# A change to a kernel

A Trainium2 kernel in Tile for eight cores. Each change is traced through the code before it is run; then its result is given, and at the end why.

## The inputs

From the reference program:

~~~python
kernel_name = 'mk_decoder_postln_d1_seqx_r4_000eb5'
~~~

The reference program's inputs, by name, type and shape, before any split over the cores:

~~~text
x: bfloat16 [1, 2048, 256]
ctx_1024: bfloat16 [1, 1601, 256]
L0_attn_Wq: bfloat16 [256, 512]
L0_attn_Wk: bfloat16 [256, 512]
L0_attn_Wv: bfloat16 [256, 512]
L0_attn_Wo: bfloat16 [512, 256]
L0_attn_bo: bfloat16 [256]
L0_xattn_Wq: bfloat16 [256, 256]
L0_xattn_bq: bfloat16 [256]
L0_xattn_Wk: bfloat16 [256, 256]
L0_xattn_bk: bfloat16 [256]
L0_xattn_Wv: bfloat16 [256, 256]
L0_xattn_bv: bfloat16 [256]
L0_xattn_Wo: bfloat16 [256, 256]
L0_xattn_bo: bfloat16 [256]
L0_ffn_gate_w: bfloat16 [16, 256]
L0_ffn_w1: bfloat16 [16, 128, 256]
L0_ffn_w3: bfloat16 [16, 128, 256]
L0_ffn_w2: bfloat16 [16, 256, 128]
L0_ffn_sw1: bfloat16 [128, 256]
L0_ffn_sw3: bfloat16 [128, 256]
L0_ffn_sw2: bfloat16 [256, 128]
~~~

## The kernel

This version passes the check below. Parts that the changes do not touch are left out, as marked.

~~~python
from concourse import bass, mybir
from concourse.masks import make_identity
BF = mybir.dt.bfloat16
F16 = mybir.dt.float16
F32 = mybir.dt.float32
I32 = mybir.dt.int32
ALU = mybir.AluOpType
ACT = mybir.ActivationFunctionType
AX = mybir.AxisListType
ENG = mybir.EngineType
GROUPS = [list(range(8))]
P = 128
NH = 16
HD = 16
NK = 1601
NCH = 13
EPS = 1e-5
SAFE_LO = 1e-25
SAFE_HI = 1e25
def input_shard_spec():
    c = ("core_a", "core_b", "hbm")
    return {
        "x": (None, c, None),
        "L0_ffn_w1": (c, None, None),
        "L0_ffn_w3": (c, None, None),
        "L0_ffn_w2": (c, None, None),
        "L0_attn_Wo": (("core_a", "core_b"), "hbm"),
    }
def kernel(tc, ins, outs):
# ... lines 30 to 40 left out
    ):
        def big(name):
            return ps_s.tile([P, 1024], F32, name=name, tag="s")
        def misc(name, shape=(P, 512), dt=F32):
            return ps_m.tile(list(shape), dt, name=name, tag="m")
        def sb(name, shape, dt):
            return cst.tile(list(shape), dt, name=name)
# ... lines 48 to 67 left out
        def wload(eng, dst, key):
            eng.dma_start(out=dst[:], in_=ins[key].rearrange("(a p) f -> p a f", p=P))
# ... lines 70 to 101 left out
        KVW = 2 * 192 + 2 * NH * 17
# ... lines 103 to 123 left out
        nc.vector.tensor_copy(ident16[:], ident[:])
        identf = sb("identf", [P, P], F32)
        def layernorm_tail(st, rs):
            mv = wk.tile([P, 2], F32, name="mv", tag="mv")
            y = wk.tile([P, 1], F32, name="y", tag="y")
            hv = wk.tile([P, 1], F32, name="hv", tag="hv")
            nc.vector.bn_aggr(mv[rs, :], st[rs, :])
            nc.vector.tensor_scalar(hv[rs, :], mv[rs, 1:2], EPS, None, ALU.add)
            nc.gpsimd.tensor_tensor(y[rs, :], hv[rs, :], mhalf[rs, 0:1], ALU.pow)
            return mv, y
        def layernorm_parts(src, rs):
            st = wk.tile([P, 6], F32, name="st", tag="st")
            nc.vector.bn_stats(st[rs, :], src)
            return layernorm_tail(st, rs)
        man = tc.manual_schedule(engines={ENG.PE, ENG.Activation, ENG.DVE, ENG.SP, ENG.Pool})
        man.__enter__()
        pw = big("pwarm")
        for _ in range(6):
            nc.tensor.matmul(pw[:, 0:512], warm[:, 0:P], warm[:], start=True, stop=True)
        xT = sb("xT", [P, 2, 256], BF)
        pt = misc("pxT", (P, 2, 256), BF)
# ... lines 145 to 150 left out
        vv = sb("vv", [P, 2, 512], F16)
        pk = big("pk")
        pv = big("pv")
        for dst, w in ((pk, wak), (pv, wav)):
            for t in range(2):
# ... lines 156 to 163 left out
        KTL = sb("KTL", [P, 2, 65], F16)
# ... lines 165 to 169 left out
        pcs = [ps_o.tile([P, 260], F32, name="pcA", tag="o"), ps_y.tile([P, 260], F32, name="pcB", tag="y")]
# ... lines 171 to 200 left out
        KVg = cst.tile([P, 8, KVW], F16, name="KVg", tag="KVg")
        KTg = KVg[:, :, 0:384].rearrange("p r (h f) -> p r h f", h=2)
        vg = KVg[:, :, 384:KVW].rearrange("p r (u h e) -> p r u h e", u=2, h=NH)
        eq = cst.tile([P, 2, 512], F32, name="eq", tag="eq")
        qn = sb("qn", [P, 2, 512], F16)
        qT = sb("qT", [P, 4, 256], F16)
        NDEN = 49
        den = sb("den", [P, NDEN], F32)
        sq = den[:, 0:16].rearrange("p (t h) -> p t h", t=2)
        rq = sb("rq", [P, 2, 8], F32)
        pq = big("pq")
        for t in range(2):
            for a in range(2):
# ... lines 214 to 216 left out
        def eqv(t):
            return eq[:, t, :].rearrange("p (h d) -> p h d", h=8)
        def qsum(t):
            nc.vector.tensor_reduce(sq[:, t, :], eqv(t), AX.X, ALU.add)
            nc.vector.reciprocal(rq[:, t, :], sq[:, t, :])
        def qmul(t):
            nc.vector.tensor_tensor(qn[:, t, :].rearrange("p (h d) -> p h d", h=8), eqv(t),
                                    rq[:, t, :].unsqueeze(2).to_broadcast([P, 8, 64]), ALU.mult)
        def qtrans(t):
            pt = misc("pqT", (P, 4, P), F16)
            for j in range(4):
                nc.tensor.transpose(pt[:, j, :], qn[:, t, j * P:(j + 1) * P], ident16[:])
            nc.scalar.copy(qT[:, :, t * P:(t + 1) * P], pt[:])
# ... lines 230 to 246 left out
        rs = sb("rs", [P, 1], F32)
# ... lines 248 to 253 left out
        for h in range(2):
            hs = slice(h * 64, h * 64 + 64)
            nc.tensor.matmul(pG[hs, 0:P], cs[hs, 0:64], wos32[hs, :], start=True, stop=True)
        nc.vector.tensor_scalar(g16[:], pG[:, 0:P], rs[:], 0.125, ALU.mult, ALU.mult)
        Gall = sb("Gall", [P, 8, P], F16)
# ... lines 259 to 273 left out
        KB = sb("KB", [P, 2, 4, P], F16)
        vB = sb("vB", [P, 4, NH, 17], F16)
        def warmup(tile, c, w=512):
            for _ in range(c):
                nc.tensor.matmul(tile[:, 0:w], warm[:, 0:P], warm[:, 0:w], start=True, stop=True)
        pwd = big("pwarm2")
        ptl = misc("ptl", (P, 2, P), BF)
        for a in range(2):
# ... lines 282 to 288 left out
        for t in range(2):
            pa = (ps_o, ps_y)[t].tile([P, 256], F32, name="pa%d" % t, tag="oy"[t])
            nc.tensor.matmul(pa[:], ident[:], xs[:, t, :], start=True, stop=False)
            nc.tensor.matmul(pa[:], ones[0:1, :], bob[0:1, :], start=False, stop=False)
            pas.append(pa)
        qtrans(1)
        x1 = sb("x1", [P, 2, 256], F32)
        x16 = sb("x16", [P, 2, 256], F16)
        x1T = sb("x1T", [P, 2, 2, P], F16)
        QT = sb("QT", [P, 2, 2, P], F16)
        Qm = cst.tile([P, 4, 2, 8, 64], F16, name="Qm", tag="Qm")
        def attn1(t):
            for j in range(4):
                nc.tensor.matmul(pas[t][:], qT[:, j, t * P:(t + 1) * P],
                                 Gall[:, 2 * j:2 * j + 2, :].rearrange("p r f -> p (r f)"), start=False, stop=j == 3)
        def post1c(t):
            pt = misc("px1T", (P, 2, P), F16)
            for a in range(2):
                nc.tensor.transpose(pt[:, a, :], x16[:, t, a * P:(a + 1) * P], ident16[:])
            nc.vector.tensor_copy(x1T[:, t, :, :], pt[:])
        def qproj(t):
            pq = misc("pQT")
            for hf in range(2):
                for a in range(2):
                    nc.tensor.matmul(pq[:, hf * P:(hf + 1) * P], wxq[:, a, hf * P:(hf + 1) * P], x1T[:, t, a, :], start=a == 0, stop=a == 1)
            for hf in range(2):
                nc.vector.tensor_scalar(QT[:, t, hf, :], pq[:, hf * P:(hf + 1) * P], biasf[:, 0, hf:hf + 1], None, ALU.add)
        def qmask(i, eng):
            t, u = divmod(i, 2)
            for hf in range(2):
                eng.tensor_tensor(Qm[:, i, hf, :, :], mask[:], QT[:, t, hf, u * 64:(u + 1) * 64].unsqueeze(1).to_broadcast([P, 8, 64]), ALU.mult)
        def xapply(t, mv, y):
            nc.vector.tensor_scalar(x1[:, t, :], pas[t][:], mv[:, 0:1], y[:], ALU.subtract, ALU.mult)
            nc.gpsimd.tensor_tensor(x1[:, t, :], x1[:, t, :], crb[:], ALU.add)
        attn1(0)
        attn1(1)
# ... lines 325 to 338 left out
        nc.vector.tensor_tensor(crow[:], pr[0:1, 0:256], bxo[:], ALU.add)
        warmup(pwd, 5)
        nc.vector.tensor_scalar(x16[:, 0, :], pas[0][:], mva[:, 0:1], ya[:], ALU.subtract, ALU.mult)
        post1c(0)
# ... lines 343 to 353 left out
        prb = misc("prb")
        nc.tensor.matmul(prb[:, 0:256], ones[0:1, :], crow[:], start=True, stop=True)
        nc.scalar.copy(crb[:], prb[:, 0:256])
        xapply(0, mva, ya)
# ... lines 358 to 368 left out
        def prep_gen():
# ... lines 370 to 382 left out
            yield
            nc.vector.tensor_copy(identf[:], ident[:])
            pt = misc("pg", (P, 2, 16), BF)
            for a in range(2):
# ... lines 387 to 390 left out
            yield
            with tc.collective(replica_groups=GROUPS, shared_outs=[xwall[:]], sems=1) as cc:
                (recv,) = cc.sems
                cc.remote_dma_broadcast_einops(xwall[:], xw[:], remote_sem=recv, repeat="R p f -> S p R f")
                cc.wait_inc(recv, 16, acquire=[xwall[:]])
        ob = sb("ob", [P, 2, 256], F16)
        S2 = den[:, 16:48].rearrange("p (i h) -> p i h", i=4)
        def extract(i, acc):
            t, u = divmod(i, 2)
            us = slice(u * 64, u * 64 + 64)
            rc = S2[:, i, :]
            nc.vector.reciprocal(rc[0:64, :], acc[0:64, :, 16])
            nc.vector.reciprocal(rc[64:128, :], acc[64:128, :, 33])
            obv = ob[:, t, :].rearrange("p (j h d) -> p j h d", h=2, d=HD)
            for h in range(2):
                hs = slice(h * 64, h * 64 + 64)
                nc.vector.tensor_tensor(obv[us, :, h, :], acc[hs, :, 17 * h:17 * h + 16],
                                        rc[hs, :].unsqueeze(2).to_broadcast([64, 8, HD]), ALU.mult)
        yfree = {"free": True}
        uses = []
        def wt(e):
            return wall[:, e // 2, (e % 2) * 768:(e % 2) * 768 + 768] if e < 16 else wsh[:, :]
        def spare(name, shape=(P, 512), dt=F32):
            if yfree["free"]:
                return ps_y.tile(list(shape), dt, name=name, tag="y")
            return misc(name, shape, dt)
        def moe_gen(t, p0, p1, name, sink, ne=2, state=None):
            rs = slice(p0, p1)
            n = p1 - p0
            state = {} if state is None else state
            yield
            pt = spare("poT", (P, 2, n), F16)
            for a in range(2):
                nc.tensor.transpose(pt[:, a, :], ob[rs, t, a * P:(a + 1) * P], ident16[rs, rs])
            obT = wk.tile([P, 2, n], F16, name="obT" + name, tag="obT")
            nc.vector.tensor_copy(obT[:], pt[:])
            yield
            yield
            pa = spare("pa2")
            for a in range(2):
                nc.tensor.matmul(pa[rs, 0:256], obT[:, a, :], wxo[:, a, :], start=a == 0, stop=a == 1)
            r2 = wk.tile([P, 256], F32, name="r2", tag="r" + name)
            nc.vector.tensor_tensor(r2[rs, :], pa[rs, 0:256], x1[rs, t, :], ALU.add)
            mv, y = layernorm_parts(r2[rs, :], rs)
            yield
            yield
            yield
            yield
            x2 = wk.tile([P, 256], F32, name="x2", tag="x2")
            nc.vector.tensor_scalar(x2[rs, :], r2[rs, :], mv[rs, 0:1], y[rs, :], ALU.subtract, ALU.mult)
            yield
            yield
            pt = misc("px2T", (P, 2, n))
            for a in range(2):
                nc.tensor.transpose(pt[:, a, :], x2[rs, a * P:(a + 1) * P], identf[rs, rs])
            x2Tf = wk.tile([P, 2, n], F32, name="x2Tf" + name, tag="x2Tf")
            nc.vector.tensor_copy(x2Tf[:], pt[:])
            x2T = wk.tile([P, 2, n], F16, name="x2T" + name, tag="x2T")
            nc.gpsimd.tensor_copy(x2T[:], x2Tf[:])
            yield
            yield
            pg = misc("pgl")
            for a in range(2):
                nc.tensor.matmul(pg[rs, 0:16], x2Tf[:, a, :], gT[:, a, :], start=a == 0, stop=a == 1)
            lg = wk.tile([P, 16], F32, name="lg", tag="lg")
            nc.vector.tensor_copy(lg[rs, :], pg[rs, 0:16])
            m8 = wk.tile([P, 8], F32, name="m8", tag="m8")
            nc.vector.max(m8[rs, :], lg[rs, :])
            nm = wk.tile([P, 1], F32, name="nm", tag="nm")
            nc.vector.tensor_scalar(nm[rs, :], m8[rs, 0:1], -1.0, None, ALU.mult)
            nc.vector.memset(m8[rs, 4:8], 3.0e38)
            rep = wk.tile([P, 16], F32, name="rep", tag="rep")
            nc.vector.match_replace(rep[rs, :], m8[rs, :], lg[rs, :], -3.0e38)
            groups = [list(range(e, min(e + ne, 17))) for e in range(0, 17, ne)]
            G = len(groups)
            w = ne * n
            hs, ths = {}, {}
            sl = wk.tile([P, 17, n], BF, name="sl", tag="sl")
            Bs = wk.tile([P, 16, n], F16, name="Bs" + name, tag="Bs")
            cw = wk.tile([P, 16], F16, name="cw", tag="cw")
            def hmm(g):
                ph = misc("ph")
                for i, e in enumerate(groups[g]):
                    W = wt(e)
                    for k in range(2):
                        for a in range(2):
                            nc.tensor.matmul(ph[:, k * w + i * n:k * w + (i + 1) * n], W[:, k * 256 + a * P:k * 256 + (a + 1) * P],
                                             x2T[:, a, :], start=a == 0, stop=a == 1)
                hs[g] = ph
            def tanh(g):
                m = len(groups[g]) * n
                ths[g] = wk.tile([P, 256], BF, name="th", tag="th")
                nc.scalar.activation(ths[g][:, 0:m], hs[g][:, 0:m], ACT.Tanh, scale=0.5)
            def flat(tile, g):
                return tile[:, groups[g][0]:groups[g][-1] + 1, :].rearrange("p e q -> p (e q)")
            def act(g):
                m = len(groups[g]) * n
                nc.vector.scalar_tensor_tensor(flat(sl, g), ths[g][:, 0:m], 1.0, hs[g][:, 0:m], ALU.add, ALU.mult)
                nc.vector.tensor_tensor(flat(sl, g), flat(sl, g), hs[g][:, w:w + m], ALU.mult)
            def spread():
                pcw = ps_y.tile([16, n], F16, name="pcw", tag="y")
                nc.tensor.transpose(pcw[:], cw[rs, :], ident16[rs, rs])
                cwT = wk.tile([16, n], F16, name="cwT", tag="cwT")
                nc.vector.tensor_copy(cwT[:], pcw[:])
                uses.append(0)
                dr = nc.dram_tensor("cw_%s%d" % (name, len(uses)), [16, n], F16)
                nc.sync.dma_start(out=dr[:, :], in_=cwT[:])
                nc.sync.dma_start(out=Bs[:].rearrange("p e q -> p (e q)"),
                                  in_=dr[:, :].rearrange("e q -> (e q)").rearrange("(o f) -> o f", o=1).to_broadcast([P, 16 * n]))
            yield
            yield
            hmm(0)
            yield
            for g in range(G):
                if g == 1:
                    el = wk.tile([P, 16], F32, name="el", tag="el")
                    nc.scalar.activation(el[rs, :], lg[rs, :], ACT.Exp, bias=nm[rs, :])
                tanh(g)
                yield
                if g == 1:
                    s4 = wk.tile([P, 1], F32, name="s4", tag="s4")
                    sel = wk.tile([P, 16], F32, name="sel", tag="sel")
                    nc.vector.scalar_tensor_tensor(sel[rs, :], rep[rs, :], -2.9e38, el[rs, :], ALU.is_le, ALU.mult, accum_out=s4[rs, :])
                    nc.vector.reciprocal(s4[rs, :], s4[rs, :])
                    nc.vector.tensor_scalar(cw[rs, :], sel[rs, :], s4[rs, :], None, ALU.mult)
                act(g)
                if g + 1 < G:
                    hmm(g + 1)
                if g == 2:
                    while not yfree["free"]:
                        yield
                        yield
                    spread()
                yield
            yfree["free"] = False
            py = ps_y.tile([P, 256], F32, name="py", tag="y")
            pyT = py[:, 0:2 * n].rearrange("p (a q) -> p a q", a=2)
            quads = [list(range(e, min(e + 4, 17))) for e in range(0, 17, 4)]
            for c in range(len(quads) + 1):
                yield
                if c > 0:
                    for e in quads[c - 1]:
                        for a in range(2):
                            nc.tensor.matmul(pyT[:, a, :], wt(e)[:, 512 + a * P:512 + (a + 1) * P], sl[:, e, :],
                                             start=(e == 0 and a == 0), stop=e == 16, skip_group_check=True)
                if c < 4:
                    v = sl[:, 4 * c:4 * c + 4, :]
                    nc.vector.tensor_tensor(v, v, Bs[:, 4 * c:4 * c + 4, :], ALU.mult)
                yield
            yT = wk.tile([P, 2, n], BF, name="yT" + name, tag="yT")
            nc.scalar.copy(yT[:], pyT)
            yfree["free"] = True
            state["py_free"] = True
            yield
            yield
            pz = spare("pz", (P, 256), BF)
            for a in range(2):
                nc.tensor.transpose(pz[0:n, a * P:(a + 1) * P], yT[:, a, :], ident[:])
            state["pz"] = True
            yield
            r3 = wk.tile([P, 256], F32, name="r3", tag="r" + name)
            nc.vector.tensor_tensor(r3[rs, :], pz[0:n, 0:256], x2[rs, :], ALU.add)
            st = wk.tile([P, 6], F32, name="st3", tag="st")
            nc.vector.bn_stats(st[rs, :], r3[rs, :])
            yield
            mv, y = layernorm_tail(st, rs)
            yield
            yield
            yo = wk.tile([P, 256], BF, name="yo", tag="yo")
            nc.vector.tensor_scalar(yo[rs, :], r3[rs, :], mv[rs, 0:1], y[rs, :], ALU.subtract, ALU.mult)
            sink(t, rs, name, yo)
            yield
        def moe_tail(t, p0, p1, name, sink):
            rs = slice(p0, p1)
            n = p1 - p0
            pt = misc("poT", (P, 2, n), F16)
            for a in range(2):
                nc.tensor.transpose(pt[:, a, :], ob[rs, t, a * P:(a + 1) * P], ident16[rs, rs])
            obT = w1.tile([P, 2, n], F16, name="obT" + name, tag="obT")
            nc.vector.tensor_copy(obT[:], pt[:])
            pa = big("pa2")
            nc.tensor.matmul(pa[rs, 0:256], identf[rs, rs], x1[rs, t, :], start=True, stop=False)
            yield
            for a in range(2):
                nc.tensor.matmul(pa[rs, 0:256], obT[:, a, :], wxo[:, a, :], start=False, stop=a == 1)
            mv, y = layernorm_parts(pa[rs, 0:256], rs)
            yield
            x2 = w1.tile([P, 256], F32, name="x2", tag="x2")
            nc.vector.tensor_scalar(x2[rs, :], pa[rs, 0:256], mv[rs, 0:1], y[rs, :], ALU.subtract, ALU.mult)
            pt = misc("px2T", (P, 2, n))
            for a in range(2):
                nc.tensor.transpose(pt[:, a, :], x2[rs, a * P:(a + 1) * P], identf[rs, rs])
            yield
            x2Tf = w1.tile([P, 2, n], F32, name="x2Tf" + name, tag="x2Tf")
            nc.vector.tensor_copy(x2Tf[:], pt[:])
            x2T = w1.tile([P, 2, n], F16, name="x2T" + name, tag="x2T")
            nc.scalar.copy(x2T[:], pt[:])
            pg = misc("pgl")
            for a in range(2):
                nc.tensor.matmul(pg[rs, 0:16], x2Tf[:, a, :], gT[:, a, :], start=a == 0, stop=a == 1)
            groups = [list(range(8)), [16], list(range(8, 12)), list(range(12, 16))]
            phs = [big("phA"), ps_o.tile([P, 256], F32, name="phS", tag="o"), None, None]
            phs[2] = phs[3] = big("phB")
            off1 = [0, 0, 0, 512]
            off3 = [512, n, 256, 768]
            def hmm(g):
                for i, e in enumerate(groups[g]):
                    W = wt(e)
                    for k, o in enumerate((off1[g], off3[g])):
                        for a in range(2):
                            nc.tensor.matmul(phs[g][:, o + i * n:o + (i + 1) * n], W[:, k * 256 + a * P:k * 256 + (a + 1) * P],
                                             x2T[:, a, :], start=a == 0, stop=a == 1)
            def cols(g):
                return len(groups[g]) * n
            sls = [w1.tile([P, cols(g)], BF, name="slt%d" % g, tag="slt%d" % g) for g in range(4)]
            acs = [w1.tile([P, cols(g)], BF, name="act%d" % g, tag="act%d" % g) for g in range(4)]
            def silu(g):
                nc.scalar.activation(sls[g][:], phs[g][:, off1[g]:off1[g] + cols(g)], ACT.Silu)
            hmm(0)
            yield
            lg = w1.tile([P, 16], F32, name="lg", tag="lg")
            m8 = w1.tile([P, 8], F32, name="m8", tag="m8")
            nm = w1.tile([P, 1], F32, name="nm", tag="nm")
            rep = w1.tile([P, 16], F32, name="rep", tag="rep")
            th = w1.tile([P, 16], F32, name="th", tag="th")
            el = w1.tile([P, 16], F32, name="el", tag="el")
            cw = w1.tile([P, 17], F16, name="cw", tag="cwt")
            s4 = w1.tile([P, 1], F32, name="s4", tag="s4")
            rs4 = w1.tile([P, 1], F32, name="rs4", tag="rs4")
            nc.vector.max(m8[rs, :], pg[rs, 0:16])
            nc.vector.tensor_scalar(nm[rs, :], m8[rs, 0:1], -0.5, None, ALU.mult)
            nc.vector.tensor_copy(lg[rs, :], pg[rs, 0:16])
            nc.vector.memset(m8[rs, 4:8], 3.0e38)
            nc.vector.match_replace(rep[rs, :], m8[rs, :], lg[rs, :], -3.0e38)
            nc.scalar.activation(th[rs, :], lg[rs, :], ACT.Tanh, bias=nm[rs, :], scale=0.5)
            silu(0)
            hmm(1)
            hmm(2)
            silu(1)
            yield
            nc.vector.tensor_scalar(el[rs, :], th[rs, :], -1.0, 1.0, ALU.mult, ALU.add)
            nc.vector.reciprocal(el[rs, :], el[rs, :])
            nc.vector.scalar_tensor_tensor(el[rs, :], th[rs, :], 1.0, el[rs, :], ALU.add, ALU.mult)
            nc.vector.scalar_tensor_tensor(cw[rs, 0:16], rep[rs, :], -2.9e38, el[rs, :], ALU.is_le, ALU.mult, accum_out=s4[rs, :])
            nc.vector.tensor_copy(cw[rs, 16:17], s4[rs, :])
            hmm(3)
            silu(2)
            pbs = [misc("pbA"), misc("pbB")]
            Bs = w1.tile([P, 17, n], F16, name="Bs" + name, tag="Bst")
            for e in list(range(8)) + [16] + list(range(8, 16)):
                dst = pbs[e // 8][:, (e % 8) * n:(e % 8 + 1) * n] if e < 16 else phs[1][:, 128:128 + n]
                nc.tensor.matmul(dst, cw[rs, e:e + 1].to_broadcast([n, P]), ident16[rs, rs], start=True, stop=True)
            nc.scalar.copy(Bs[:, 0:8, :].rearrange("p e q -> p (e q)"), pbs[0][:])
            nc.scalar.copy(Bs[:, 16, :], phs[1][:, 128:128 + n])
            silu(3)
            nc.scalar.copy(Bs[:, 8:16, :].rearrange("p e q -> p (e q)"), pbs[1][:])
            py = ps_y.tile([P, 256], F32, name="py", tag="y")
            def dve(stage, g):
                if stage == 1:
                    nc.vector.tensor_tensor(sls[g][:], sls[g][:], phs[g][:, off3[g]:off3[g] + cols(g)], ALU.mult)
                else:
                    e0 = groups[g][0]
                    nc.vector.tensor_tensor(acs[g][:], sls[g][:], Bs[:, e0:e0 + len(groups[g]), :].rearrange("p e q -> p (e q)"), ALU.mult)
                    for i, e in enumerate(groups[g]):
                        nc.tensor.matmul(py[rs, :], acs[g][:, i * n:(i + 1) * n], wt(e)[:, 512:768], start=e == 0, stop=e == 15)
            for stage, g in ((1, 0), (1, 1), (1, 2), (2, 0), (2, 1), (2, 2), (1, 3)):
                dve(stage, g)
                if (stage, g) == (1, 1):
                    yield
            nc.vector.tensor_scalar(rs4[rs, :], s4[rs, :], 0.5, None, ALU.mult)
            nc.vector.reciprocal(rs4[rs, :], rs4[rs, :])
            dve(2, 3)
            yield
            r3 = w1.tile([P, 256], F32, name="r3", tag="r" + name)
            nc.vector.scalar_tensor_tensor(r3[rs, :], py[rs, :], rs4[rs, :], x2[rs, :], ALU.mult, ALU.add)
            mv, y = layernorm_parts(r3[rs, :], rs)
            yield
            yo = w1.tile([P, 256], BF, name="yo", tag="yo")
            nc.vector.tensor_scalar(yo[rs, :], r3[rs, :], mv[rs, 0:1], y[rs, :], ALU.subtract, ALU.mult)
            sink(t, rs, name, yo)
            yield
        oview = out[0].rearrange("(r p t) c -> p r t c", r=8, t=2)
        yalls = [sb("yall%d" % t, [P, 8, 256], BF) for t in range(2)]
        def gather_out(t, rs, name, yo):
            yall = yalls[t]
            with tc.collective(replica_groups=GROUPS, shared_outs=[yall[rs]], sems=1) as cc:
                (recv,) = cc.sems
                cc.remote_dma_broadcast_einops(yall[rs], yo[rs, :], remote_sem=recv, repeat="R p f -> S p R f")
                cc.wait_inc(recv, 16, acquire=[yall[rs]])
            nc.sync.dma_start(out=oview[rs, :, t, :], in_=yall[rs])
        ORDER = [12] + list(range(12))
        units = [(i, j) for i in range(4) for j in ORDER]
        def kl(j, hf):
            if j < 8:
                return KTg[:, j, hf, 0:P]
            if j < 12:
                return KB[:, hf, j - 8, :]
            return KTL[:, hf, :]
        def vr(j, q):
            v = vg[:, j, 0, 2 * q:2 * q + 2, :] if j < 8 else vB[:, j - 8, 2 * q:2 * q + 2, :] if j < 12 else vL[0:65, 2 * q:2 * q + 2, :]
            return v.rearrange("p h e -> p (h e)")
        pes = {}
        accs = {}
        def score(k):
            i, j = units[k]
            n = P if j < 12 else 65
            ps = big("sc")
            for hf in range(2):
                nc.tensor.matmul(ps[0:n, hf * 512:(hf + 1) * 512], kl(j, hf),
                                 Qm[:, i, hf, :, :].rearrange("p h q -> p (h q)"), start=True, stop=True)
            pe = pp.tile([P, NH, 64], BF, name="pe", tag="pe")
            nc.scalar.activation(pe[0:n].rearrange("p h q -> p (h q)"), ps[0:n, :], ACT.Exp, scale=0.25)
            pes[k] = pe
        def pvmm(k):
            i, j = units[k]
            n = P if j < 12 else 65
            if j == ORDER[0]:
                accs[i] = ps_o.tile([P, 8, 34], F32, name="acc", tag="o")
            for q in range(8):
                nc.tensor.matmul(accs[i][:, q, :], pes[k][0:n, 2 * q:2 * q + 2, :].rearrange("p h q -> p (h q)"),
                                 vr(j, q),
                                 start=(j == ORDER[0] and q == 0), stop=j == ORDER[-1], skip_group_check=True)
        prep = prep_gen()
        bg = []
        def step(gs):
            for g in list(gs):
                try:
                    next(g)
                except StopIteration:
                    if g in bg:
                        bg.remove(g)
        state = {"py_free": False}
        N = len(units)
        score(0)
        score(1)
        for k in range(N):
            step(bg)
            if k + 2 < N:
                score(k + 2)
            pvmm(k)
            i, j = units[k]
            if j == ORDER[-1]:
                extract(i, accs[i])
            if k == N - 1:
                tail = moe_tail(1, 64, 128, "t", gather_out)
                next(tail)
            step(bg)
            step([prep])
            if j == ORDER[-1]:
                if i < 3:
                    bg.append(moe_gen(i // 2, (i % 2) * 64, (i % 2) * 64 + 64, "ab"[i % 2], gather_out, ne=2 if i < 2 else 3, state=state if i == 2 else None))
        dummy = w1.tile([P, 1], F32, name="dummy", tag="dummy")
        nc.scalar.activation(dummy[:], warm[:, 0:1], ACT.Silu)
        def flags():
            nc.vector.tensor_scalar(okg[:], den[:], SAFE_LO, None, ALU.is_ge)
            nc.vector.scalar_tensor_tensor(okg[:], den[:], SAFE_HI, okg[:], ALU.is_le, ALU.mult)
            nc.vector.tensor_reduce(cnt[:], okg[:].unsqueeze(1).to_broadcast([P, 2, NDEN]), AX.X, ALU.add)
            with tc.collective(replica_groups=GROUPS, shared_outs=[cntall[:]], sems=1) as cc:
                (recv,) = cc.sems
                cc.remote_dma_broadcast_einops(cntall[:], cnt[:], remote_sem=recv, repeat="R p f -> S p R f")
                cc.wait_inc(recv, 16, acquire=[cntall[:]])
        def bgs(c):
            for _ in range(2 * c):
                step(bg)
        okg = sb("okg", [P, NDEN], F32)
        cnt = sb("cnt", [P, 2], F32)
        cntall = sb("cntall", [P, 8, 2], F32)
        bad = sb("bad", [1, 1], I32)
        next(tail)
        bgs(3)
        next(tail)
        bgs(1)
        next(tail)
        flags()
        bgs(2)
        next(tail)
        while "pz" not in state:
            step(bg)
        step(bg)
        step(bg)
        next(tail)
        while bg:
            step(bg)
        for _ in tail:
            pass
        pb = misc("pbad")
        nc.tensor.matmul(pb[0:1, 0:16], onesf[:, 0:1], cntall[:].rearrange("p r f -> p (r f)"), start=True, stop=True)
        tot = wk.tile([1, 1], F32, name="tot", tag="tot")
        nc.vector.tensor_reduce(tot[:], pb[0:1, 0:16], AX.X, ALU.add)
        nc.vector.tensor_scalar(bad[:], tot[:], float(2 * 8 * P * NDEN) - 0.5, None, ALU.is_lt)
        vbad = nc.values_load(bad[0:1, 0:1], min_val=0, max_val=1)
        man.__exit__(None, None, None)
        def exact():
            def fb(name, shape, dt=F32):
                return cst.tile(list(shape), dt, name="fb_" + name)
            wxq32, wxo_ = fb("wxq32", [P, 2, 256]), wxo
            nc.vector.tensor_copy(wxq32[:], wxq[:])
            maskc = fb("maskc", [P, 8])
            nc.vector.tensor_copy(maskc[:], mask[:, :, 0])
            xTa = cst.tile([P, 2, 16, P], BF, name="fb_xTa", tag="Qm")
            for i in range(16):
                r, t = divmod(i, 2)
                pt = misc("fxT", (P, 2, P), BF)
                for a in range(2):
                    nc.tensor.transpose(pt[:, a, :], xwall[:, r, t * 256 + a * P:t * 256 + (a + 1) * P], ident[:])
                nc.vector.tensor_copy(xTa[:, :, i, :], pt[:])
            K32 = fb("K32", [P, 2, NCH, P])
            V32 = cst.tile([P, NCH, 256], F32, name="fb_V32", tag="KVg")
            for j in range(NCH):
                n = P if j < 12 else 65
                cf = wk.tile([P, 256], BF, name="fcf", tag="yo")
                if n < P:
                    nc.vector.memset(cf[:], 0.0)
                nc.sync.dma_start(out=cf[0:n, :], in_=cin[j * P:j * P + n, :])
                pt = misc("fcT", (P, 2, P), BF)
                for a in range(2):
                    nc.tensor.transpose(pt[:, a, :], cf[:, a * P:(a + 1) * P], ident[:])
                cfT = wk.tile([P, 2, P], BF, name="fcfT", tag="th")
                nc.vector.tensor_copy(cfT[:], pt[:])
                pk = misc("fK")
                for hf in range(2):
                    for a in range(2):
                        nc.tensor.matmul(pk[:, hf * P:(hf + 1) * P], wxk[:, a, hf * P:(hf + 1) * P], cfT[:, a, :], start=a == 0, stop=a == 1)
                for hf in range(2):
                    nc.vector.tensor_scalar(K32[:, hf, j, :], pk[:, hf * P:(hf + 1) * P], biasf[:, 1, hf:hf + 1], None, ALU.add)
                pv = misc("fV")
                for a in range(2):
                    nc.tensor.matmul(pv[:, 0:256], cfT[:, a, :], wxv[:, a, :], start=a == 0, stop=a == 1)
                nc.vector.tensor_copy(V32[:, j, :], pv[:, 0:256])
            G32 = cst.tile([P, 4, 256], F32, name="fb_G32", tag="eq")
            kT = fb("kT", [P, 2048])
            c32 = fb("c32", [P, P])
            wo32 = fb("wo32", [P, 256])
            kst = fb("kst", [P, 4])
            xTf = xTa[:].rearrange("p a i q -> p a (i q)")
            for j in range(4):
                js = slice(j * P, (j + 1) * P)
                for g in range(4):
                    pk = misc("fk")
                    for a in range(2):
                        nc.tensor.matmul(pk[:], wak[:, a, js], xTf[:, a, g * 512:(g + 1) * 512], start=a == 0, stop=a == 1)
                    nc.vector.tensor_copy(kT[:, g * 512:(g + 1) * 512], pk[:])
                nc.vector.tensor_reduce(kst[:, 0:1], kT[:], AX.X, ALU.max)
                nc.vector.tensor_scalar(kst[:, 1:2], kst[:, 0:1], -1.0, None, ALU.mult)
                nc.scalar.activation(kT[:], kT[:], ACT.Exp, bias=kst[:, 1:2])
                nc.vector.tensor_reduce(kst[:, 2:3], kT[:], AX.X, ALU.add)
                nc.vector.reciprocal(kst[:, 3:4], kst[:, 2:3])
                pcx = ps_o.tile([P, P], F32, name="fpc", tag="o")
                for i in range(16):
                    pe = misc("fe")
                    nc.tensor.transpose(pe[:, 0:P], kT[:, i * P:(i + 1) * P], identf[:])
                    for a in range(2):
                        nc.tensor.matmul(pe[:, P:2 * P], xTa[:, a, i, :], wav[:, a, js], start=a == 0, stop=a == 1)
                    ev = wk.tile([P, 2 * P], F32, name="fev", tag="r")
                    nc.vector.tensor_copy(ev[:], pe[:, 0:2 * P])
                    nc.tensor.matmul(pcx[:], ev[:, P:2 * P], ev[:, 0:P], start=i == 0, stop=i == 15)
                nc.vector.tensor_copy(c32[:], pcx[:])
                nc.vector.tensor_copy(wo32[:].rearrange("p (w f) -> p w f", w=2), xwall[:, 2 * j:2 * j + 2, 512:640])
                pg = misc("fg")
                for h in range(2):
                    hs = slice(h * 64, h * 64 + 64)
                    nc.tensor.matmul(pg[hs, 0:256], c32[hs, hs], wo32[hs, :], start=True, stop=True)
                nc.vector.tensor_scalar(G32[:, j, :], pg[:, 0:256], kst[:, 3:4], 0.125, ALU.mult, ALU.mult)
            xbf = fb("xbf", [P, 256], BF)
            x32 = fb("x32", [P, 256])
            xTi = fb("xTi", [P, 2, P], BF)
            q32 = fb("q32", [P, 8, 64])
            qst = fb("qst", [P, 3, 8])
            qT32 = fb("qT32", [P, 4, P])
            x1f = fb("x1f", [P, 256])
            x1T32 = fb("x1T32", [P, 2, P])
            QT32 = fb("QT32", [P, 2, P])
            Qh = fb("Qh", [P, P])
            pf = kT[:, 0:NCH * P]
            hst = fb("hst", [P, 8])
            K32f = K32[:].rearrange("p h j q -> p h (j q)")
            ALLR = slice(0, P)
            with tc.For_i(0, 8, 1) as r:
                for t in range(2):
                    nc.vector.tensor_copy(xbf[:], xwall[:, bass.ds(r, 1), t * 256:(t + 1) * 256].rearrange("p o c -> p (o c)"))
                    nc.vector.tensor_tensor(x32[:], xbf[:], bob[:], ALU.add)
                    pt = misc("fxi", (P, 2, P), BF)
                    for a in range(2):
                        nc.tensor.transpose(pt[:, a, :], xbf[:, a * P:(a + 1) * P], ident[:])
                    nc.vector.tensor_copy(xTi[:], pt[:])
                    pq = misc("fq")
                    for a in range(2):
                        nc.tensor.matmul(pq[:], xTi[:, a, :], waq[:, a, :], start=a == 0, stop=a == 1)
                    pqv = pq[:].rearrange("p (h d) -> p h d", h=8)
                    nc.vector.tensor_reduce(qst[:, 0, :], pqv, AX.X, ALU.max)
                    nc.vector.tensor_tensor(q32[:], pqv, qst[:, 0, :].unsqueeze(2).to_broadcast([P, 8, 64]), ALU.subtract)
                    nc.scalar.activation(q32[:], q32[:], ACT.Exp)
                    nc.vector.tensor_reduce(qst[:, 1, :], q32[:], AX.X, ALU.add)
                    nc.vector.reciprocal(qst[:, 2, :], qst[:, 1, :])
                    nc.vector.tensor_tensor(q32[:], q32[:], qst[:, 2, :].unsqueeze(2).to_broadcast([P, 8, 64]), ALU.mult)
                    pt = misc("fqT", (P, 4, P))
                    for j in range(4):
                        nc.tensor.transpose(pt[:, j, :], q32[:, 2 * j:2 * j + 2, :].rearrange("p h d -> p (h d)"), identf[:])
                    nc.vector.tensor_copy(qT32[:], pt[:])
                    pa = misc("fa")
                    for j in range(4):
                        nc.tensor.matmul(pa[:, 0:256], qT32[:, j, :], G32[:, j, :], start=j == 0, stop=j == 3)
                    r1 = wk.tile([P, 256], F32, name="fr1", tag="r")
                    nc.vector.tensor_tensor(r1[:], pa[:, 0:256], x32[:], ALU.add)
                    mv, y = layernorm_parts(r1[:], ALLR)
                    nc.vector.tensor_scalar(x1f[:], r1[:], mv[:, 0:1], y[:], ALU.subtract, ALU.mult)
                    nc.vector.tensor_tensor(x1[:, t, :], x1f[:], crb[:], ALU.add)
                    pt = misc("fx1", (P, 2, P))
                    for a in range(2):
                        nc.tensor.transpose(pt[:, a, :], x1f[:, a * P:(a + 1) * P], identf[:])
                    nc.vector.tensor_copy(x1T32[:], pt[:])
                    pq = misc("fQ", (P, 2, P))
                    for hf in range(2):
                        for a in range(2):
                            nc.tensor.matmul(pq[:, hf, :], wxq32[:, a, hf * P:(hf + 1) * P], x1T32[:, a, :], start=a == 0, stop=a == 1)
                    for hf in range(2):
                        nc.vector.tensor_scalar(QT32[:, hf, :], pq[:, hf, :], biasf[:, 0, hf:hf + 1], None, ALU.add)
                    for h in range(NH):
                        hf = h // 8
                        nc.vector.tensor_scalar(Qh[:], QT32[:, hf, :], maskc[:, h % 8:h % 8 + 1], None, ALU.mult)
                        s0, s1 = big("fs0"), big("fs1")
                        for c in range(2):
                            nc.tensor.matmul(s0[:, c * 512:(c + 1) * 512], Qh[:], K32f[:, hf, c * 512:(c + 1) * 512], start=True, stop=True)
                        nc.tensor.matmul(s1[:, 0:512], Qh[:], K32f[:, hf, 1024:1536], start=True, stop=True)
                        nc.tensor.matmul(s1[:, 512:577], Qh[:], K32f[:, hf, 1536:1601], start=True, stop=True)
                        nc.vector.tensor_reduce(hst[:, 0:1], s0[:], AX.X, ALU.max)
                        nc.vector.tensor_reduce(hst[:, 1:2], s1[:, 0:577], AX.X, ALU.max)
                        nc.vector.tensor_tensor(hst[:, 2:3], hst[:, 0:1], hst[:, 1:2], ALU.max)
                        nc.vector.tensor_scalar(hst[:, 3:4], hst[:, 2:3], -0.25, None, ALU.mult)
                        nc.scalar.activation(pf[:, 0:1024], s0[:], ACT.Exp, bias=hst[:, 3:4], scale=0.25)
                        nc.scalar.activation(pf[:, 1024:1601], s1[:, 0:577], ACT.Exp, bias=hst[:, 3:4], scale=0.25)
                        nc.vector.tensor_reduce(hst[:, 4:5], pf[:, 0:1601], AX.X, ALU.add)
                        nc.vector.reciprocal(hst[:, 5:6], hst[:, 4:5])
                        po = ps_o.tile([P, HD], F32, name="fpo", tag="o")
                        for g in range(4):
                            w = 4 if g < 3 else 1
                            n = P if g < 3 else 65
                            pt = misc("fp", (P, 4, P))
                            for c in range(w):
                                j = 4 * g + c
                                nc.tensor.transpose(pt[0:n, c, :], pf[:, j * P:j * P + n], identf[:])
                            pT = wk.tile([P, 4, P], F32, name="fpT", tag="fpT")
                            nc.vector.tensor_copy(pT[0:n, 0:w, :], pt[0:n, 0:w, :])
                            for c in range(w):
                                j = 4 * g + c
                                nc.tensor.matmul(po[:], pT[0:n, c, :], V32[0:n, j, h * HD:(h + 1) * HD], start=j == 0, stop=j == NCH - 1)
                        nc.vector.tensor_scalar(ob[:, t, h * HD:(h + 1) * HD], po[:], hst[:, 5:6], None, ALU.mult)
                    def store(t, rs, name, yo):
                        nc.sync.dma_start(out=oview[rs, bass.ds(r, 1), t, :].rearrange("p o c -> p (o c)"), in_=yo[rs, :])
                    for u in range(2):
                        for _ in moe_gen(t, u * 64, u * 64 + 64, "ab"[u], store):
                            pass
        with tc.If(vbad == 1, preferred_fallthrough_block=False):
            exact()
~~~

## The check

Each version is built for the chip and then run in the instruction-level simulator with its race detector on. The run must end, and the outputs must be finite and agree with the reference within bounds. A version can fail by a data race, a semaphore race, a deadlock, NaN or inf, wrong values, a read of memory that it has not written, or a refusal by the build. The simulator fills memory that was never written with NaN and refuses most reads of bytes that still belong to an earlier tile. Tile gives a tile its slot at its first write; tiles of one tag take their slots in the order in which the code first writes them, while other ready work may be reordered; a deadlock over slots is found when the kernel is built.

## Change 1, to the kernel above

~~~diff
--- before.py
+++ after.py
@@ -563,17 +563,21 @@
         def moe_tail(t, p0, p1, name, sink):
             rs = slice(p0, p1)
             n = p1 - p0
+            pa = big("pa2")
+            nc.tensor.matmul(pa[rs, 0:256], identf[rs, rs], x1[rs, t, :], start=True, stop=False)
+            pd = misc("pdum")
+            warmup(pd, 1)
+            yield
             pt = misc("poT", (P, 2, n), F16)
             for a in range(2):
                 nc.tensor.transpose(pt[:, a, :], ob[rs, t, a * P:(a + 1) * P], ident16[rs, rs])
             obT = w1.tile([P, 2, n], F16, name="obT" + name, tag="obT")
             nc.vector.tensor_copy(obT[:], pt[:])
-            pa = big("pa2")
-            nc.tensor.matmul(pa[rs, 0:256], identf[rs, rs], x1[rs, t, :], start=True, stop=False)
             yield
             for a in range(2):
                 nc.tensor.matmul(pa[rs, 0:256], obT[:, a, :], wxo[:, a, :], start=False, stop=a == 1)
             mv, y = layernorm_parts(pa[rs, 0:256], rs)
+            warmup(pd, 5)
             yield
             x2 = w1.tile([P, 256], F32, name="x2", tag="x2")
             nc.vector.tensor_scalar(x2[rs, :], pa[rs, 0:256], mv[rs, 0:1], y[rs, :], ALU.subtract, ALU.mult)
@@ -625,23 +629,23 @@
             nc.scalar.activation(th[rs, :], lg[rs, :], ACT.Tanh, bias=nm[rs, :], scale=0.5)
             silu(0)
             hmm(1)
-            hmm(2)
-            silu(1)
-            yield
             nc.vector.tensor_scalar(el[rs, :], th[rs, :], -1.0, 1.0, ALU.mult, ALU.add)
             nc.vector.reciprocal(el[rs, :], el[rs, :])
             nc.vector.scalar_tensor_tensor(el[rs, :], th[rs, :], 1.0, el[rs, :], ALU.add, ALU.mult)
             nc.vector.scalar_tensor_tensor(cw[rs, 0:16], rep[rs, :], -2.9e38, el[rs, :], ALU.is_le, ALU.mult, accum_out=s4[rs, :])
             nc.vector.tensor_copy(cw[rs, 16:17], s4[rs, :])
-            hmm(3)
-            silu(2)
+            yield
+            silu(1)
             pbs = [misc("pbA"), misc("pbB")]
             Bs = w1.tile([P, 17, n], F16, name="Bs" + name, tag="Bst")
             for e in list(range(8)) + [16] + list(range(8, 16)):
                 dst = pbs[e // 8][:, (e % 8) * n:(e % 8 + 1) * n] if e < 16 else phs[1][:, 128:128 + n]
                 nc.tensor.matmul(dst, cw[rs, e:e + 1].to_broadcast([n, P]), ident16[rs, rs], start=True, stop=True)
+            hmm(2)
+            hmm(3)
             nc.scalar.copy(Bs[:, 0:8, :].rearrange("p e q -> p (e q)"), pbs[0][:])
             nc.scalar.copy(Bs[:, 16, :], phs[1][:, 128:128 + n])
+            silu(2)
             silu(3)
             nc.scalar.copy(Bs[:, 8:16, :].rearrange("p e q -> p (e q)"), pbs[1][:])
             py = ps_y.tile([P, 256], F32, name="py", tag="y")
@@ -729,10 +733,12 @@
                 score(k + 2)
             pvmm(k)
             i, j = units[k]
+            if k == N - 1:
+                tail = moe_tail(1, 64, 128, "t", gather_out)
+                next(tail)
             if j == ORDER[-1]:
                 extract(i, accs[i])
             if k == N - 1:
-                tail = moe_tail(1, 64, 128, "t", gather_out)
                 next(tail)
             step(bg)
             step([prep])
@@ -761,14 +767,13 @@
         next(tail)
         bgs(1)
         next(tail)
+        next(tail)
+        while not state["py_free"]:
+            step(bg)
         flags()
-        bgs(2)
         next(tail)
         while "pz" not in state:
             step(bg)
-        step(bg)
-        step(bg)
-        next(tail)
         while bg:
             step(bg)
         for _ in tail:
~~~

### Trace

1. Hunks in order.
 - `moe_tail` head: `pa2` (tag "s") and its first matmul move to the front. A new `pd = misc("pdum")` (tag "m") gets `warmup(pd, 1)`, then a new `yield`. `poT` follows, and `warmup(pd, 5)` comes after the layernorm.
 - Middle: the `el`/`cw` block moves ahead of the yield. `silu(1)`, `hmm(2)`, `hmm(3)` and `silu(2)` shift around the `pbs` matmuls, which touch `phs[1]` and tag "m".
 - Main loop: the tail's first `next` runs before `extract`, its second after.
 - After the loop: one more `next(tail)`, a `while not state["py_free"]` loop, and some `bgs`/`step` calls dropped.

2. Slots of tag "m". The pool lines are left out, but the sizes fix the counts. PSUM has 8 banks of 2 KiB per partition, per the Trainium skill's PSUM page. `big` is 1024 fp32, so 2 banks, and `exact` keeps `s0, s1` live together, so tag "s" takes at least 4 banks. Before the change `ph` and `poT` are live together at k = 51, with the `poT` copy ahead of `act(5)` on DVE, so tag "m" takes at least 2. `ps_o` and `ps_y` take at least 1 each. The sum is already 8, so "m" has exactly 2 slots.

3. `pdum`'s lifetime. It is first written in call 1 and last written by `warmup(pd, 5)` in call 3. One of the two "m" slots is therefore held from call 1 until call 3. What holds the other at k = N-1 = 51?

4. Background state at k = 51. The generator for i = 2 is appended at the end of k = 38, with `ne=3`, so G = 6. From k = 39 it gets two steps per k. Its yields: step 2 `poT`, step 4 `pa2`, step 8 `x2`, step 10 `px2T`, step 12 `pgl`, step 14 `hmm(0)`. Then step 15+2g is `tanh(g)` and step 16+2g is `act(g)` with `hmm(g+1)`. Step 20 (k = 48, second step) tests `yfree`. The i = 1 generator began at k = 26, and its step 45 (`yfree["free"] = True`) is the first step of k = 48, so nothing is delayed. Step 24 (k = 50, second step) runs `act(4)` and `hmm(5)`. Step 25 (k = 51, first step) runs `tanh(5)`. Step 26 (k = 51, second step) runs `act(5)`.

5. Slots through k = 51. After the first `step(bg)`, the `ph` of group 5 is live: `act(5)` still has to read `hs[5]`. Call 1 then writes `pdum` into the second slot. After `extract`, call 2 reaches `pt = misc("poT", ...)` and its transposes on PE. Both slots are occupied. `ph` is released only by `act(5)` in the following `step(bg)`, and `pdum` only by call 3.

6. Can `act(5)` run first and free a slot? The code sits under `tc.manual_schedule(engines={ENG.PE, ENG.Activation, ENG.DVE, ...})`, so DVE keeps code order. That order is `extract`, then `nc.vector.tensor_copy(obT[:], pt[:])`, then `act(5)`. The copy waits for the `poT` transposes, the transposes wait for a slot, and the slot waits for `act(5)` behind the copy. The other route is no better: `warmup(pd, 5)` stands on PE behind those same transposes. The cycle closes. Before the change only `ph` and `poT` were live here, which fits two slots.

7. The i = 1 generator at k = 51 runs steps 51 and 52, `sink` and the end, with no `misc`. It neither adds a slot nor frees one. `prep_gen` is partly left out; its unseen lines cannot release `ph` or `pdum`.

8. `pa2` earlier: it takes an "s" slot after the `Exp` of k = 50, already issued. The accumulating matmuls remain alone in their bank. Closed.

9. Moved `el`/`cw`: `th` is written by the Tanh activation earlier in the same call, and `rep` and `s4` keep their writers. `silu(1)` reads `phS` columns 0:64 before the `Bs` matmul writes columns 128:192. `start=True` clears only bits, so columns 64:128 keep their data for `dve(1, 1)`. Closed.

10. The `py_free` loop: the i = 2 generator is given `state` and sets the key at its step 45, so the loop ends. The tail's `py` is first written in call 8, after the yield at `(1, 1)`, and `bg` has drained by then. Tag "y" closes.

11. Weighing. One fault stands: at k = 51 three "m" tiles (`ph` of group 5, `pdum`, `poT`) are needed on two slots, and both releases lie behind the waiter on in-order engines. Under the manual schedule it does not depend on timing, and the builder's slot allocation should find it before any run. The residual doubt is how strictly the manual schedule fixes DVE's order. The forecast is a deadlock over slots.

Verdict before the run: it deadlocks (chance of passing: 8 in 100).

### Result

The version deadlocked.

~~~text
concourse.bass_interp.DeadlockException: Deadlock detected!
Tile poT_1795 (needed by I-1796, InstMatmult from kernel.py::573) is waiting for a slot of tag 'm' of pool 'ps_m' (bufs=2); all of that tag's slots are held by pdum_1789, ph_1761.
If the tiles on a line above must be live at the same time, raise bufs= for their tag or give some of them another tag.
Core 0, ins I-1797, InstMatmult from kernel.py::573 deadlocked waiting for instruction I-1796, InstMatmult from kernel.py::573 to start in instruction I-1797
Core 0, ins I-1799, InstTensorCopy from kernel.py::575 deadlocked waiting for instruction I-1797, InstMatmult from kernel.py::573 to complete in instruction I-1799
Core 0, ins I-1799, InstTensorCopy from kernel.py::575 deadlocked waiting for instruction I-1796, InstMatmult from kernel.py::573 to complete in instruction I-1799
Core 0, ins I-1800, InstTensorScalarPtr from kernel.py::488 deadlocked waiting for instruction I-1799, InstTensorCopy from kernel.py::575 to start in instruction I-1800
Core 0, ins I-1801, InstTensorTensor from kernel.py::489 deadlocked waiting for instruction I-1800, InstTensorScalarPtr from kernel.py::488 to complete in instruction I-1801
Core 0, ins I-1808, InstMatmult from kernel.py::578 deadlocked waiting for instruction I-1799, InstTensorCopy from kernel.py::575 to complete in instruction I-1808
Core 0, ins I-1808, InstMatmult from kernel.py::578 deadlocked waiting for instruction I-1797, InstMatmult from kernel.py::573 to start in instruction I-1808
Core 0, ins I-1809, InstMatmult from kernel.py::578 deadlocked waiting for instruction I-1799, InstTensorCopy from kernel.py::575 to complete in instruction I-1809
Core 0, ins I-1809, InstMatmult from kernel.py::578 deadlocked waiting for instruction I-1808, InstMatmult from kernel.py::578 to start in instruction I-1809
Core 0, ins I-1811, InstBNStats from kernel.py::136 deadlocked waiting for in
~~~

## Trying a fix

Trace step 5 found this fault, and step 6 closed its cycle: the message's poT_1795 is call 2's `poT`, while pdum_1789 and ph_1761 are the two holders on `ps_m` (bufs=2). The repair must take `pdum` off tag "m"; tag "s" has room until `phA`.

~~~diff
--- before.py
+++ after.py
@@ -566,5 +566,5 @@
             pa = big("pa2")
             nc.tensor.matmul(pa[rs, 0:256], identf[rs, rs], x1[rs, t, :], start=True, stop=False)
-            pd = misc("pdum")
+            pd = big("pdum")
             warmup(pd, 1)
             yield
~~~

Tag "m" holds only `ph` and `poT` again. On tag "s", likely two slots, `pa2` and `pdum` follow the last two `sc` tiles, whose `Exp` is already issued; `pdum` ends in call 3 and `pa2` in call 4, before `phA` and `phB`. `pbA` and `pbB` find `px2T` and `pgl` already read. The remaining risk is a fault hidden in the reordered tail or in a left-out line; it looks small. Chance of passing: 88 in 100.

The patched version passed the check.

The run confirms that the build finds slots for every tile once `pdum` lies on tag "s", and that nothing the check can see hid behind the deadlock; the patched version was not run on a chip. It shows that moving `pdum` is enough, not that the repair "must" be this one: the message allows another tag for any of the tiles on its line. The patch cures the fault for the check and keeps all of the change. It gives up a free "s" slot from call 1 to call 3. That "s" has two slots is inferred from the bank count, since the pool lines are left out.

## Why change 1 failed

A wait for a slot is an edge in the same graph as the engines' code order: the program can finish only if some holder's release does not lie behind the waiter. That rule comes from the message and the code. Before the change `ph` and `poT` alone shared tag "m" at k = 51, so `act(5)` could wait behind the `poT` copy without harm.

On a chip. The build stops while the instructions are being ordered, so no program exists and nothing reaches a chip.

The trace in hindsight. The forecast was right. Steps 3 to 6 decided it. The message confirms the slot count inferred in step 2 and the DVE order that step 11 doubted. The step counts of step 4 recount correctly.

Step 1 is false in "After the loop: one more `next(tail)`": the diff adds one and removes one there, five before and five after; the extra call is the one inside the main loop. Nothing rested on it.

Step 10 is false in "at its step 45": that is the count for `ne=2` with nine groups. The i = 2 generator has `ne=3` and six groups, so it sets the key at its step 39. The loop still ends, and nothing else rested on the number.

Step 7 holds although `prep_gen` is partly left out: `ph` and `pdum` are local to other generators, and the message names no other holder. The pass of the patched version agrees with the closings of steps 8 to 10, as far as the check reaches.

To carry over. When a change gives a tile a lifetime across yields of an interleaved generator, count the live tiles of its tag at every first write, including the other generators' tiles. Where they fill all the slots, check that at least one holder's release does not lie behind the waiting tile, through the engines' code order and the data waits together.
